# A change to a kernel

A Trainium2 kernel in raw Bass. Each change is traced through the code before it is run; then its result is given, and at the end why.

## The inputs

The reference program's inputs, by name, type and shape:

~~~text
x: float32 [625, 1024]
src: int32 [20000]
dst: int32 [20000]
edge_type_2: int32 [20000]
L0_gnn_ln_weight: float32 [1024]
L0_gnn_W_rel: float32 [2, 1024, 286]
L0_gnn_W_root: float32 [1024, 286]
L0_gnn_conv_bias: float32 [286]
L0_gnn_wo_weight: float32 [286, 1024]
L0_ffn_rW: float32 [1024, 8]
L0_ffn_rb: float32 [8]
L0_ffn_W1: float32 [8, 1024, 256]
L0_ffn_b1: float32 [8, 256]
L0_ffn_W2: float32 [8, 256, 1024]
L0_ffn_b2: float32 [8, 1024]
L0_ffn_sW1: float32 [2, 1024, 256]
L0_ffn_sb1: float32 [2, 256]
L0_ffn_sW2: float32 [2, 256, 1024]
L0_ffn_sb2: float32 [2, 1024]
~~~

## The kernel

This version passes the check below. Parts that the changes do not touch are left out, as marked.

~~~python
import concourse.bass as bass
from concourse import mybir
from contextlib import ExitStack
F32 = mybir.dt.float32
F32R = mybir.dt.float32r
F16 = mybir.dt.float16
I32 = mybir.dt.int32
U32 = mybir.dt.uint32
ALU = mybir.AluOpType
ACT = mybir.ActivationFunctionType
AX = mybir.AxisListType
class Tally:
    def __init__(self, sem):
        self.sem, self.n, self.off = sem, 0, 0
    def mark(self, ins):
        ins.then_inc(self.sem, 1)
        self.n += 1
        return self.n + self.off
    def now(self):
        return self.n + self.off
def window_regs(eng, win, NW, at, G):
    first = eng.value_load(win[0:1, bass.ds(at, 1)], min_val=0, max_val=G - 1)
    number = eng.value_load(win[0:1, bass.ds(NW + at, 1)], min_val=1, max_val=G)
    before = eng.value_load(win[0:1, bass.ds(2 * NW + at, 1)], min_val=0, max_val=NW * G)
    return first, number, before
def program(nc, x, src, dst, rel, ln_w, w_rel, w_root, conv_b, wo, rw, rb, w1, b1, w2, b2, sw1, sb1, sw2, sb2, out):
    N, D = x.shape
    E = src.shape[0]
    R, _, F = w_rel.shape
    NE, _, HID = w1.shape
    NS = sw1.shape[0]
    NX = NE + NS
    P = 128
    T = -(-N // P)
    rows = [min(P, N - t * P) for t in range(T)]
    KD = D // P
    KH = HID // P
    NP = 628
    NL = NP // 2
    CE = 125
    CG = 4
    EG = CG * CE
    G = E // EG
    assert G * EG == E
    KEYS = R * N
    WK = 126
    WD = WK // R
    NW = -(-KEYS // WK)
    ND = NW * WD
    NSRC = N + 1
    NSL = NSRC // 2
    FK = 96
    KF = -(-F // FK)
    frows = [min(FK, F - k * FK) for k in range(KF)]
    DH = D // 2
    ctx = ExitStack()
    with ctx:
        def sb(name, shape, dt=F32):
            return ctx.enter_context(nc.sbuf_tensor(name, shape, dt))
        def sem(name):
            return ctx.enter_context(nc.semaphore(name))
        xt = sb("xt", [P, 2, KD, NP], F32R)
        y_acc = sb("y_acc", [P, T, D])
        ident = sb("ident", [P, P])
        W_REL, W_ROOT, W_O = R * KD * F, KD * F, KF * D
        UNIT = KD * HID
        assert UNIT == KH * D
        arena_r = sb("arena_r", [P, 8 * UNIT + 4 * KH * NP], F32R)
        at = 0
        def cut(n):
            nonlocal at
            at += n
            return arena_r[:, at - n:at]
        rel_hl = [cut(W_REL).rearrange("p (r k f) -> p r k f", r=R, k=KD) for _ in range(2)]
# ... lines 75 to 78 left out
        at = 0
# ... lines 80 to 88 left out
        a_t = big[:, 0:T * R * ND].rearrange("p (s r d) -> p s r d", s=T, r=R)
        wb = big[:, 0:NX * NP].rearrange("p (e n) -> p e n", e=NX)
        SLOT = KD * F
        raw = sb("raw", [P, 2 * SLOT])
        slot = [raw[:, i * SLOT:(i + 1) * SLOT] for i in range(2)]
        h_rel = raw[:, 0:T * R * F].rearrange("p (t r f) -> p t r f", t=T, r=R)
        cnt_sb = [raw[0:WK, 2 * SLOT - (u + 1) * NSRC:2 * SLOT - u * NSRC] for u in range(2)]
        assert T * R * F + 2 * NSRC <= 2 * SLOT
        work = sb("work", [P, 2 * D])
        src_i = work[0:G, 0:EG].bitcast(I32)
        key_f = work[0:G, EG:2 * EG]
        src_f = work[0:G, 2 * EG:3 * EG]
        key_hot = [work[0:CE, c * (WK // 2):(c + 1) * (WK // 2)].bitcast(F16) for c in range(CG)]
        hot_at = CG * WK // 2
        src_hot = [work[0:CE, hot_at + c * NSL:hot_at + (c + 1) * NSL].bitcast(F16) for c in range(CG)]
# ... lines 104 to 107 left out
        iota = late[:, 0:NW * WK // 2].bitcast(F16)
        b2_sb = late[0:NX, :]
        mid = sb("mid", [P, 3 * F])
        z_sb, m_sb, e_sb = (mid[:, i * F:(i + 1) * F] for i in range(3))
        w_t = mid[0:NX, 0:NP]
        key_t = mid[0:CE, 0:CG * G].rearrange("p (j g) -> p j g", j=CG)
        src_t = mid[0:CE, CG * G:2 * CG * G].rearrange("p (j g) -> p j g", j=CG)
        diag = mid[0:WK, 2 * CG * G:2 * CG * G + WK]
# ... lines 116 to 123 left out
        b1_t = sb("b1_t", [P, NX * KH])
# ... lines 125 to 127 left out
        rstd = sb("rstd", [P, T])
        minus_half = sb("minus_half", [P, 1])
        rstd_1 = sb("rstd_1", [P, T])
        nmr = sb("nmr", [P, T])
# ... lines 132 to 140 left out
        win = sb("win", [1, 3 * NW], I32)
        cnt = sb("cnt", [WK, 2])
        inv = sb("inv", [WK, 2])
# ... lines 144 to 153 left out
        w_sb = sb("w_sb", [P, T, NX])
        ps = [ctx.enter_context(nc.psum_tensor(f"ps{i}", [P, 2, 512], F32)) for i in range(4)]
        def ps_rows(n):
            return ps[n % 2 if n < T else 1][:, :, :].rearrange("p a (b c) -> p (a b) c", c=P)
# ... lines 158 to 162 left out
        s_b2 = sem("s_b2")
        s_raw = [sem(f"s_raw{i}") for i in range(2)]
        s_const = sem("s_const")
        s_hi = sem("s_hi")
        s_lo = sem("s_lo")
# ... lines 168 to 172 left out
        s_rt = sem("s_rt")
        s_win = sem("s_win")
# ... lines 175 to 179 left out
        s_xh = sem("s_xh")
# ... lines 181 to 183 left out
        s_xlo = sem("s_xlo")
        s_hot = [sem(f"s_hot{u}") for u in range(2)]
        s_used = [sem(f"s_used{u}") for u in range(2)]
        s_c = sem("s_c")
        s_cs = sem("s_cs")
        s_dgc = sem("s_dgc")
        s_dg = sem("s_dg")
        s_ct = sem("s_ct")
        s_at = sem("s_at")
        s_h = sem("s_h")
        s_hs = sem("s_hs")
        s_agg = sem("s_agg")
        s_m = sem("s_m")
# ... lines 197 to 200 left out
        s_ylo = sem("s_ylo")
# ... lines 202 to 205 left out
        s_b1t = sem("s_b1t")
        s_bt = sem("s_bt")
# ... lines 208 to 211 left out
        s_gd = sem("s_gd")
        s_ge = sem("s_ge")
        s_w = sem("s_w")
        s_wt = sem("s_wt")
        s_wts = sem("s_wts")
# ... lines 217 to 219 left out
        f_g = sem("f_g")
# ... lines 221 to 226 left out
        NG = 5
        NPAIR = NX // 2
        NRP = NE // 2
        def unit(pair, u):
            return NG + 4 * pair + u
        def w_slot(u):
            return (NG + u) % 2
# ... lines 234 to 236 left out
            def load_x(t):
                sp.dma_start(y_acc[0:rows[t], t, :], x[t * P:t * P + rows[t], :]).then_inc(s_x[t], 16)
            def raw_free(n):
                if not isinstance(n, int) or n >= 2:
                    sp.wait_ge(s_lo, n - 1)
# ... lines 242 to 264 left out
            def load_pair(w1s, w2s, pair):
                for u in range(4):
                    raw_free(unit(pair, u))
                    s = w_slot(u)
                    if u < 2:
                        sp.dma_start(slot[s][:, 0:UNIT].rearrange("p (k n) -> p k n", k=KD),
                                     w1s(u)).then_inc(s_raw[s], 16)
                    else:
                        sp.dma_start(slot[s][:, 0:UNIT].rearrange("p (k n) -> p k n", k=KH),
                                     w2s(u - 2)).then_inc(s_raw[s], 16)
# ... lines 275 to 285 left out
        N_CONST = 14
        def kf2(v, n):
            return v.rearrange("p (k n) -> p k n", k=n)
        gnn_units = [(kf2(slot[0], KD), rel_hl[0][:, 0], rel_hl[1][:, 0]),
                     (kf2(slot[1], KD), rel_hl[0][:, 1], rel_hl[1][:, 1]),
                     (kf2(slot[0], KD), root_hl[0], root_hl[1]),
                     (kf2(slot[1][0:FK, 0:2 * D], 2), wo_hl[0][0:FK, 0:2], wo_hl[1][0:FK, 0:2]),
                     (slot[0][0:frows[2], 0:D], wo_hl[0][0:frows[2], 2], wo_hl[1][0:frows[2], 2])]
        @block.gpsimd
        def _(pool):
# ... lines 296 to 320 left out
            own = Tally(s_p)
            pool.wait_ge(s_const, N_CONST)
            def row_scale(t, n):
                r = rows[t]
                pool.wait_ge(s_mv, n + 1)
                own.mark(pool.tensor_scalar(rstd[0:r, t:t + 1], mv[0:r, t, 1:2], 1.0, 1e-5, ALU.mult, ALU.add))
                pool.wait_ge(s_p, own.n)
                own.mark(pool.tensor_tensor(rstd[0:r, t:t + 1], rstd[0:r, t:t + 1], minus_half[0:r, :], ALU.pow))
                pool.wait_ge(s_p, own.n)
                own.mark(pool.tensor_scalar(rstd_1[0:r, t:t + 1], rstd[0:r, t:t + 1], 1.0, 1.0, ALU.mult, ALU.add))
                pool.tensor_scalar(nmr[0:r, t:t + 1], mv[0:r, t, 0:1], rstd[0:r, t:t + 1], -1.0,
                                   ALU.mult, ALU.mult).then_inc(s_ln, 1)
            row_scale(0, 0)
            for t in range(T):
                r = rows[t]
                if t + 1 < T:
                    row_scale(t + 1, t + 1)
                pool.wait_ge(s_h0, t + 1)
                own.mark(pool.tensor_scalar(rms[0:r, t:t + 1], sumsq[0:r, t:t + 1], 1.0 / D, 1e-6,
                                            ALU.mult, ALU.add))
                pool.wait_ge(s_p, own.n)
                pool.tensor_tensor(rms[0:r, t:t + 1], rms[0:r, t:t + 1], minus_half[0:r, :],
                                   ALU.pow).then_inc(s_rms, 1)
            for n, (raw_v, hi_v, lo_v) in enumerate(gnn_units):
                pool.wait_ge(s_hi, n + 1)
                pool.tensor_tensor(lo_v, raw_v, hi_v.bitcast(F32), ALU.subtract).then_inc(s_lo, 1)
            for t in range(T):
                row_scale(t, T + t)
        def unit_views(u):
            raw_v = slot[w_slot(u)][:, 0:UNIT]
            if u < 2:
                return [kf2(raw_v, KD)] + [w[:, u] for w in w1_hl]
            return [kf2(raw_v, KH)] + [w[:, u - 2] for w in w2_hl]
        def block_of(b):
            return b // 2, b % 2
        @block.scalar
        def _(act):
            v = Tally(s_a)
            for to, frm in ((dst_i, dst), (rel_i, rel), (src_i, src)):
                act.dma_start(to, frm.rearrange("(p e) -> p e", e=EG)).then_inc(s_edge, 16)
            act.dma_start(b1_rows[0:NE * KH, :], b1.rearrange("e (m p) -> (e m) p", p=P)).then_inc(s_b1, 16)
            act.dma_start(b1_rows[NE * KH:NX * KH, :], sb1.rearrange("e (m p) -> (e m) p", p=P)).then_inc(s_b1, 16)
            def split_rows(t, n):
                act.wait_ge(s_xr, n + 1)
                act.activation(xt[:, 0, :, t * P:t * P + rows[t]],
                               ps_rows(n)[:, :, 0:rows[t]], ACT.Copy).then_inc(s_xhi, 1)
            for s in range(T + 1):
                if s < T:
                    t, r = s, rows[s]
                    act.wait_ge(s_ln, t + 1)
# ... lines 371 to 375 left out
                    act.wait_ge(s_a, v.n)
                    act.activation(xn[t % 2][0:r, :], h0[t % 2][0:r, :], ACT.Square,
                                   accum_out=sumsq[0:r, t:t + 1]).then_inc(s_h0, 1)
                    act.activation(y_acc[0:r, t, :], y_acc[0:r, t, :], ACT.Identity,
                                   bias=nmr[0:r, t:t + 1], scale=rstd_1[0:r, t:t + 1]).then_inc(s_xh, 1)
                if s >= 1:
                    split_rows(s - 1, s - 1)
            for n, (raw_v, hi_v, lo_v) in enumerate(gnn_units):
                act.wait_ge(s_raw[n % 2], 16 * (n // 2 + 1))
                act.activation(hi_v, raw_v, ACT.Copy).then_inc(s_hi, 1)
            act.wait_ge(s_small, 32)
            act.activation(rw_hl[:, :, 0, :], rw_sb[:, :, :], ACT.Copy).then_inc(s_rw, 1)
            act.wait_ge(s_bt, 1)
            act.activation(b1_t[:, :], ps[2][:, 1, 0:NX * KH], ACT.Copy).then_inc(s_b1t, 1)
            act.activation(ident_r[:, :], ident[:, :], ACT.Copy).then_inc(s_b1t, 1)
            act.wait_ge(s_n, T)
            act.wait_ge(s_lo, NG)
            def window_out(w):
                act.wait_ge(s_ct, w + 2)
                act.activation(a_t[:, 0:T - 1, :, w * WD:(w + 1) * WD],
                               ps[2][:, 0, 0:(T - 1) * WK].rearrange("p (s d r) -> p s r d", s=T - 1, r=R),
                               ACT.Copy)
                act.activation(a_t[0:rows[-1], T - 1, :, w * WD:(w + 1) * WD],
                               ps[2][0:rows[-1], 1, 0:WK].rearrange("p (d r) -> p r d", r=R),
                               ACT.Copy).then_inc(s_at, 1)
            for i in range(NW // 2):
                for u in range(2):
                    w = 2 * i + u
                    act.wait_ge(s_c, w + 1)
                    act.wait_ge(s_ct, 2 * i + 1)
                    act.activation(cnt_sb[u].rearrange("p (a n) -> p a n", a=2), ps[u][0:WK, :, 0:NSL], ACT.Copy,
                                   accum_out=cnt[:, u:u + 1]).then_inc(s_cs, 1)
                window_out(2 * i)
                act.wait_ge(s_h, i + 1)
                act.activation(h_rel[0:rows[i], i], ps[3][0:rows[i], :, 0:F], ACT.Copy).then_inc(s_hs, 1)
                window_out(2 * i + 1)
            for s in range(T + 4):
                if s < T:
                    r = rows[s]
                    act.wait_ge(s_m, s + 1)
                    act.activation(e_sb[0:r, :], m_sb[0:r, :], ACT.Exp).then_inc(s_e, 1)
                t = s - 1
# ... lines 418 to 436 left out
            def split_hi(pair, u):
                n = unit(pair, u)
                raw_v, hi_v, _ = unit_views(u)
                act.wait_ge(s_raw[w_slot(u)], 16 * ((n - w_slot(u)) // 2 + 1) if isinstance(pair, int)
                            else 16 * ((NG + u - w_slot(u)) // 2 + 1) + 32 * pair)
                if u < 2:
                    act.wait_ge(f_h, 2 * KH * pair)
                else:
                    act.wait_ge(f_y, 2 * T * pair)
                act.activation(hi_v, raw_v, ACT.Copy).then_inc(s_hi, 1)
            def hidden(pair, q, first_expert):
                hq = 2 * KH * pair + q
                act.wait_ge(f_h, hq + 1)
                act.wait_ge(f_lo, hq - 1) if not isinstance(hq, int) or hq >= 1 else None
                e = first_expert + q // KH
                col = b1_t[:, bass.ds(e * KH + q % KH, 1)] if not isinstance(e, int) else \
                    b1_t[:, e * KH + q % KH:e * KH + q % KH + 1]
                act.activation(g_sb[q % 2].rearrange("p (a n) -> p a n", a=2), ps[q % 2][:, :, 0:NL],
                               ACT.Gelu, bias=col).then_inc(f_g, 1)
            def hidden_hi(pair, q):
                hq = 2 * KH * pair + q
                act.wait_ge(f_m, hq + 1)
                act.wait_ge(f_y, 2 * T * pair)
                act.activation(ht_hl[0][:, q, :], g_sb[q % 2], ACT.Copy).then_inc(f_hi, 1)
# ... lines 461 to 483 left out
            def wb_copy(e):
                act.wait_ge(s_wb, e + 1)
                act.activation(wb[:, e, 0:N + 1], ps[2 + e % 2][:, :, :].rearrange("p a n -> p (a n)")[:, 0:N + 1],
                               ACT.Copy).then_inc(s_wbs, 1)
# ... lines 488 to 494 left out
        def _(dve):
            v = Tally(s_v)
            def step(ins):
                v.mark(ins)
                dve.wait_ge(s_v, v.n)
# ... lines 500 to 507 left out
            def stats(t, n, ready, value):
                r = rows[t]
                dve.wait_ge(ready, value)
                for h in range(2):
                    v.mark(dve.bn_stats(st[0:r, h, :], y_acc[0:r, t, h * 512:(h + 1) * 512]))
                dve.wait_ge(s_v, v.n)
                dve.bn_aggr(mv[0:r, t, :], st[0:r, :, :]).then_inc(s_mv, 1)
                dve.wait_ge(s_mv, n + 1)
            def split_rows_lo(t, n):
                dve.wait_ge(s_xhi, n + 1)
                cols = slice(t * P, t * P + rows[t])
                dve.tensor_tensor(xt[:, 1, :, cols], ps_rows(n)[:, :, 0:rows[t]],
                                  xt[:, 0, :, cols].bitcast(F32), ALU.subtract).then_inc(s_xlo, 1)
            def ranges():
                dve.wait_ge(s_kt, 1)
                dve.tensor_copy(key_t, ps[2][0:CE, 0, 0:CG * G].rearrange("p (j g) -> p j g", j=CG))
                step(dve.tensor_copy(src_t, ps[2][0:CE, 0, CG * G:2 * CG * G].rearrange("p (j g) -> p j g", j=CG)))
                kmin, kmax = ps[3][0:NW, 0, 0:G], ps[3][0:NW, 0, G:2 * G]
                step(dve.tensor_scalar(act_a, kmax, first_key[:, :], None, ALU.is_ge))
                step(dve.scalar_tensor_tensor(act_a, kmin, last_key[:, :], act_a, ALU.is_le, ALU.mult))
                step(dve.tensor_tensor(act_b, act_a, down, ALU.mult))
                step(dve.tensor_tensor(act_a, act_a, up, ALU.mult))
                step(dve.tensor_reduce(rng[:, 0:1], act_b, AX.X, ALU.max))
                step(dve.tensor_reduce(rng[:, 1:2], act_a, AX.X, ALU.max))
                step(dve.tensor_scalar(rng[:, 2:3], rng[:, 0:1], -1.0, float(G), ALU.mult, ALU.add))
                step(dve.tensor_scalar(rng[:, 2:3], rng[:, 2:3], float(G - 1), None, ALU.min))
                step(dve.tensor_tensor(rng[:, 3:4], rng[:, 1:2], rng[:, 2:3], ALU.subtract))
                dve.tensor_scalar(rng[:, 3:4], rng[:, 3:4], 1.0, None, ALU.max).then_inc(s_rng, 1)
            for s in range(T + 2):
# ... lines 537 to 539 left out
                if 0 <= t < T:
# ... lines 541 to 544 left out
                    dve.scalar_tensor_tensor(xn[t % 2][0:r, :], h0[t % 2][0:r, :], rms[0:r, t:t + 1],
                                             lnw_row[0:r, :], ALU.mult, ALU.mult).then_inc(s_n, 1)
                t = s - 2
                if 0 <= t < T:
                    split_rows_lo(t, t)
                if s == 0:
                    ranges()
            dve.wait_ge(s_rt, 1)
            dve.tensor_copy(win[:, :], ps[3][0:1, 1, 0:3 * NW]).then_inc(s_win, 1)
            dve.wait_ge(s_win, 1)
            with dve.Fori(0, NW // 2) as i:
                for u in range(2):
                    first, number, before = window_regs(dve, win, NW, 2 * i + u, G)
                    with dve.Fori(0, number) as j:
                        group = nc.s_assert_within(
                            first + j, 0, G - 1, skip_runtime_bounds_check_because=
                            "first + number is the end of the window's range, at most G whatever the keys are")
                        for h in range(2):
                            dve.wait_ge(s_used[h], before + j + 1)
                            for c in (2 * h, 2 * h + 1):
                                dve.tensor_scalar(key_hot[c], iota[0:CE, bass.ds(2 * WK * i + WK * u, WK)],
                                                  key_t[:, c, bass.ds(group, 1)], None, ALU.is_equal)
                                ins = dve.tensor_scalar(src_hot[c], iota[0:CE, 0:NSRC],
                                                        src_t[:, c, bass.ds(group, 1)], None, ALU.is_equal)
                            ins.then_inc(s_hot[h], 1)
                for u in range(2):
                    dve.wait_ge(s_cs, 2 * i + u + 1)
                    dve.wait_ge(s_ct, 2 * i + u + 1)
                    base = 2 * (2 * i + u)
                    dve.tensor_scalar(cnt[:, u:u + 1], cnt[:, u:u + 1], 1.0, None, ALU.max).then_inc(s_dgc, 1)
                    dve.wait_ge(s_dgc, base + 1)
                    dve.reciprocal(inv[:, u:u + 1], cnt[:, u:u + 1]).then_inc(s_dgc, 1)
                    dve.wait_ge(s_dgc, base + 2)
                    dve.tensor_scalar(diag, ident[0:WK, 0:WK], inv[:, u:u + 1], None,
                                      ALU.mult).then_inc(s_dg, 1)
            dve.wait_ge(s_rw, 1)
            dve.tensor_tensor(rw_hl[:, :, 1, :], rw_sb[:, :, :], rw_hl[:, :, 0, :].bitcast(F32),
                              ALU.subtract).then_inc(s_rw, 1)
            for s in range(T + 5):
                if s < T:
# ... lines 585 to 588 left out
                    step(dve.tensor_tensor(z_sb[0:r, :], ps[2 + s % 2][0:r, 0, 0:F], bias_row[0:r, :], ALU.add))
                    dve.tensor_scalar(m_sb[0:r, :], z_sb[0:r, :], 0.0, None, ALU.min).then_inc(s_m, 1)
                    step(dve.tensor_scalar(z_sb[0:r, :], z_sb[0:r, :], 0.0, None, ALU.max))
                    dve.wait_ge(s_e, s + 1)
# ... lines 593 to 613 left out
            def split_lo(pair, u):
                raw_v, hi_v, lo_v = unit_views(u)
                dve.wait_ge(s_hi, unit(pair, u) + 1)
                dve.tensor_tensor(lo_v, raw_v, hi_v.bitcast(F32), ALU.subtract).then_inc(s_lo, 1)
# ... lines 618 to 648 left out
            def hidden_scale(pair, q, e):
                hq = 2 * KH * pair + q
                dve.wait_ge(f_g, hq + 1)
                if e is None:
                    dve.tensor_scalar(g_sb[q % 2], g_sb[q % 2], 1.0 / NS, None, ALU.mult).then_inc(f_m, 1)
                else:
                    row = wb[:, bass.ds(e + q // KH, 1), :].rearrange("p a n -> p (a n)") \
                        if not isinstance(e, int) else wb[:, e + q // KH, :]
                    dve.tensor_tensor(g_sb[q % 2], g_sb[q % 2], row, ALU.mult).then_inc(f_m, 1)
            def hidden_lo(pair, q):
                hq = 2 * KH * pair + q
                dve.wait_ge(f_hi, hq + 1)
                dve.tensor_tensor(ht_hl[1][:, q, :], g_sb[q % 2], ht_hl[0][:, q, :].bitcast(F32),
                                  ALU.subtract).then_inc(f_lo, 1)
            def add_block(pair, b):
                t, h = block_of(b)
                n = 2 * T * pair + b
                dve.wait_ge(f_y, n + 1)
                dve.wait_ge(f_acc, n - 2 * T + 1) if not isinstance(pair, int) or pair > 0 else None
                dve.tensor_tensor(y_acc[0:rows[t], t, h * DH:(h + 1) * DH], y_acc[0:rows[t], t, h * DH:(h + 1) * DH],
                                  ps[2 + b % 4 // 2][0:rows[t], b % 2, :], ALU.add).then_inc(f_acc, 1)
            def pair_dve(pair, e, last):
# ... lines 671 to 681 left out
                    hidden_lo(pair, q)
                if e is None:
                    dve.wait_ge(s_wt, 1)
                    dve.tensor_copy(w_t[:, 0:N], ps[2][0:NX, :, :].rearrange("p a n -> p (a n)")[:, 0:N]) \
                       .then_inc(s_wts, 1)
                for b in range(2 * T):
                    add_block(pair, b)
# ... lines 689 to 699 left out
        def _(pe):
            def hilo(out_ap, parts, start=True, stop=True):
                n = 3 * len(parts)
                k = 0
                for (lh, ll), (rh, rl) in parts:
                    for a, b in ((lh, rh), (lh, rl), (ll, rh)):
                        ins = pe.matmul(out_ap, a, b, start=start and k == 0, stop=stop and k == n - 1)
                        k += 1
                return ins
            for primed in (*s_used, s_ct):
                pe.sem_inc(primed, 1)
            pe.wait_ge(s_const, N_CONST)
            pe.wait_ge(s_kf, 1)
            for n, v in enumerate((key_f, src_f)):
# ... lines 714 to 720 left out
            pe.wait_ge(s_b1, 32)
            pe.transpose(ps[2][:, 1, 0:NX * KH], b1_rows[:, :], ident[0:NX * KH, 0:NX * KH]).then_inc(s_bt, 1)
            def rows_t(source, ready, t, n):
                pe.wait_ge(ready, t + 1)
                if n >= 2:
                    pe.wait_ge(s_xlo, n - 1 if n < T else n)
                for k in range(KD):
                    ins = pe.transpose(ps_rows(n)[:, k, 0:rows[t]], source[t % 2][0:rows[t], k * P:(k + 1) * P],
                                       ident[0:rows[t], 0:rows[t]])
                ins.then_inc(s_xr, 1)
# ... lines 731 to 733 left out
            pe.matmul(ps[3][0:1, 1, 0:NW], rng[:, 2:3], ident[0:NW, 0:NW], start=True, stop=True)
            pe.matmul(ps[3][0:1, 1, NW:2 * NW], rng[:, 3:4], ident[0:NW, 0:NW], start=True, stop=True)
            pe.matmul(ps[3][0:1, 1, 2 * NW:3 * NW], rng[:, 3:4], tri[:, :], start=True, stop=True).then_inc(s_rt, 1)
            for t in range(2, T):
                rows_t(xn, s_n, t, t)
            pe.wait_ge(s_b1t, 1)
            pe.wait_ge(s_win, 1)
            pe.wait_ge(s_xlo, T)
            def window_counts(w):
                first, number, before = window_regs(pe, win, NW, w, G)
                u = w % 2
                if w >= 2:
                    pe.wait_ge(s_cs, w - 1)
                for a in range(2):
                    pe.matmul(ps[u][0:WK, a, 0:NSL], zeros[:, 0:WK], zeros[:, 0:NSL],
                              start=True, stop=False)
                with pe.Fori(0, number) as j:
                    for h in range(2):
                        pe.wait_ge(s_hot[h], before + j + 1)
                        for c in (2 * h, 2 * h + 1):
                            for a in range(2):
                                ins = pe.matmul(ps[u][0:WK, a, 0:NSL], key_hot[c],
                                                src_hot[c][:, a * NSL:(a + 1) * NSL], start=False, stop=False)
                        ins.then_inc(s_used[h], 1)
                for a in range(2):
                    ins = pe.matmul(ps[u][0:WK, a, 0:NSL], zeros[:, 0:WK], zeros[:, 0:NSL],
                                    start=False, stop=True)
                ins.then_inc(s_c, 1)
            def window_transpose(w):
                pe.wait_ge(s_dg, w + 1)
                if w >= 1:
                    pe.wait_ge(s_at, w)
                for s in range(T):
                    ins = pe.matmul(ps[2][0:rows[s], s // 4, (s % 4) * WK:(s % 4 + 1) * WK],
                                    cnt_sb[w % 2][:, s * P:s * P + rows[s]], diag, start=True, stop=True)
                ins.then_inc(s_ct, 1)
            def project(t, r):
                cols = slice(t * P, t * P + rows[t])
                return hilo(ps[3][0:rows[t], r, 0:F],
                            [((xt[:, 0, k, cols], xt[:, 1, k, cols]), (rel_hl[0][:, r, k], rel_hl[1][:, r, k]))
                             for k in range(KD)])
            for i in range(NW // 2):
                window_counts(2 * i)
                if i == 0:
                    pe.wait_ge(s_lo, R)
                else:
                    pe.wait_ge(s_hs, i)
                project(i, 0)
                window_counts(2 * i + 1)
                window_transpose(2 * i)
                project(i, 1).then_inc(s_h, 1)
                window_transpose(2 * i + 1)
            def aggregate(t):
                pe.wait_ge(s_ylo, t - 1) if t >= 2 else None
                cols = slice(t * P, t * P + rows[t])
                o = ps[2 + t % 2][0:rows[t], 0, 0:F]
                hilo(o, [((xt[:, 0, k, cols], xt[:, 1, k, cols]), (root_hl[0][:, k], root_hl[1][:, k]))
                         for k in range(KD)], stop=False)
                for r in range(R):
                    for s in range(T):
                        ins = pe.matmul(o, a_t[0:rows[s], s, r, cols], h_rel[0:rows[s], s, r, :],
                                        start=False, stop=(r == R - 1 and s == T - 1))
                ins.then_inc(s_agg, 1)
            pe.wait_ge(s_lo, NG)
            pe.wait_ge(s_at, NW)
            pe.wait_ge(s_hs, T)
            for s in range(T + 4):
                if s < T:
                    aggregate(s)
                t = s - 1
                if 0 <= t < T:
                    pe.wait_ge(s_y, t + 1)
                    for k in range(KF):
                        ins = pe.transpose(ps[2 + t % 2][0:frows[k], 1, k * P:k * P + rows[t]],
                                           z_sb[0:rows[t], k * FK:k * FK + frows[k]], ident[0:rows[t], 0:rows[t]])
                    ins.then_inc(s_yt, 1)
                t = s - 2
                if 0 <= t < T:
                    pe.wait_ge(s_ylo, t + 1)
                    if t >= 1:
                        pe.wait_ge(s_x2, t)
# ... lines 815 to 832 left out
            def up_expert(pair, e):
                pe.wait_ge(s_lo, unit(pair, e) + 1)
                for m in range(KH):
                    q = KH * e + m
                    hq = 2 * KH * pair + q
                    if not isinstance(pair, int) or hq >= 2:
                        pe.wait_ge(f_g, hq - 1)
                    for a in range(2):
                        ins = hilo(ps[q % 2][:, a, 0:NL],
                                   [((w1_hl[0][:, e, k, m * P:(m + 1) * P], w1_hl[1][:, e, k, m * P:(m + 1) * P]),
                                     (xt[:, 0, k, a * NL:(a + 1) * NL], xt[:, 1, k, a * NL:(a + 1) * NL]))
                                    for k in range(KD)])
                    ins.then_inc(f_h, 1)
            def down_pair(pair, bias):
                def part(b, experts, start, stop):
                    t, h = block_of(b)
                    cols = slice(t * P, t * P + rows[t])
                    return hilo(ps[2 + b % 4 // 2][0:rows[t], b % 2, :],
                                [((ht_hl[0][:, KH * e + m, cols], ht_hl[1][:, KH * e + m, cols]),
                                  (w2_hl[0][:, e, m, h * DH:(h + 1) * DH], w2_hl[1][:, e, m, h * DH:(h + 1) * DH]))
                                 for e in experts for m in range(KH)], start=start, stop=stop)
                def opened(b):
                    n = 2 * T * pair + b
                    if not isinstance(n, int) or n >= 4:
                        pe.wait_ge(f_acc, n - 1 if b < 2 else n - 3)
                    if bias:
                        t, h = block_of(b)
                        pe.matmul(ps[2 + b % 4 // 2][0:rows[t], b % 2, :], w_t[:, t * P:t * P + rows[t]],
                                  b2_sb[:, h * DH:(h + 1) * DH], start=True, stop=False)
                    return not bias
                pe.wait_ge(s_lo, unit(pair, 2) + 1)
                pe.wait_ge(f_lo, 2 * KH * pair + KH)
                for b in range(4):
                    part(b, (0,), opened(b), False)
                pe.wait_ge(s_lo, unit(pair, 3) + 1)
                pe.wait_ge(f_lo, 2 * KH * pair + 2 * KH)
                for b in range(2 * T):
                    if b < 4:
                        ins = part(b, (1,), False, True)
                    else:
                        ins = part(b, (0, 1), opened(b), True)
                    ins.then_inc(f_y, 1)
            def pair_pe(pair):
                up_expert(pair, 0)
                up_expert(pair, 1)
                down_pair(pair, False)
# ... lines 879 to 882 left out
                                   g_t[:, t * P:t * P + rows[t]], ident[0:2 * NE, 0:2 * NE])
            ins.then_inc(s_g, 1)
            up_expert(0, 1)
            pe.wait_ge(s_w, 1)
            for t in range(T):
                ins = pe.transpose(ps[2][:, :, :].rearrange("p a n -> p (a n)")[0:NX, t * P:t * P + rows[t]],
                                   w_sb[0:rows[t], t, :], ident[0:rows[t], 0:rows[t]])
            ins.then_inc(s_wt, 1)
            pe.wait_ge(s_wts, 1)
            pe.wait_ge(s_b2, 32)
            down_pair(0, True)
            pe.wait_ge(s_wr, 1)
            pe.wait_ge(s_b1t, 2)
            for e in range(NE):
                if e < 2:
# ... lines 898 to 911 left out
INS = ["x", "src", "dst", "edge_type_2", "L0_gnn_ln_weight", "L0_gnn_W_rel", "L0_gnn_W_root", "L0_gnn_conv_bias",
       "L0_gnn_wo_weight", "L0_ffn_rW", "L0_ffn_rb", "L0_ffn_W1", "L0_ffn_b1", "L0_ffn_W2", "L0_ffn_b2",
       "L0_ffn_sW1", "L0_ffn_sb1", "L0_ffn_sW2", "L0_ffn_sb2"]
def kernel(**inputs):
# ... lines 916 to 920 left out
    for name in INS:
        a = np.ascontiguousarray(inputs[name])
        arrays[f"in_{name}"] = a
        args.append(nc.dram_tensor(f"in_{name}", a.shape, mybir.dt.from_np(a.dtype), kind="ExternalInput").ap())
    out = nc.dram_tensor("out", inputs["x"].shape, F32, kind="ExternalOutput").ap()
# ... lines 926 to 928 left out
~~~

## The check

Each version is built for the chip and then run in the instruction-level simulator with its race detector on. The run must end, and the outputs must be finite and agree with the reference within bounds. A version can fail by a data race, a semaphore race, a deadlock, NaN or inf, wrong values, a read of memory that it has not written, or a refusal by the build. The simulator fills memory that was never written with NaN and refuses most reads of bytes that still belong to an earlier tile.

## Change 1, to the kernel above

~~~diff
--- before.py
+++ after.py
@@ -91,9 +91,11 @@
         SLOT = KD * F
         raw = sb("raw", [P, 2 * SLOT])
         slot = [raw[:, i * SLOT:(i + 1) * SLOT] for i in range(2)]
-        h_rel = raw[:, 0:T * R * F].rearrange("p (t r f) -> p t r f", t=T, r=R)
+        h_at = {0: SLOT - 2 * R * F, 1: SLOT - R * F, 2: 0, 3: SLOT, 4: R * F}
+        assert T == len(h_at) and 4 * R * F <= SLOT and SLOT - 2 * R * F >= D
+        h_rel = [raw[:, h_at[t]:h_at[t] + R * F].rearrange("p (r f) -> p r f", r=R) for t in range(T)]
         cnt_sb = [raw[0:WK, 2 * SLOT - (u + 1) * NSRC:2 * SLOT - u * NSRC] for u in range(2)]
-        assert T * R * F + 2 * NSRC <= 2 * SLOT
+        assert R * F + 2 * NSRC <= SLOT
         work = sb("work", [P, 2 * D])
         src_i = work[0:G, 0:EG].bitcast(I32)
         key_f = work[0:G, EG:2 * EG]
@@ -186,7 +188,6 @@
         s_used = [sem(f"s_used{u}") for u in range(2)]
         s_c = sem("s_c")
         s_cs = sem("s_cs")
-        s_dgc = sem("s_dgc")
         s_dg = sem("s_dg")
         s_ct = sem("s_ct")
         s_at = sem("s_at")
@@ -327,9 +328,15 @@
                 pool.wait_ge(s_p, own.n)
                 own.mark(pool.tensor_tensor(rstd[0:r, t:t + 1], rstd[0:r, t:t + 1], minus_half[0:r, :], ALU.pow))
                 pool.wait_ge(s_p, own.n)
-                own.mark(pool.tensor_scalar(rstd_1[0:r, t:t + 1], rstd[0:r, t:t + 1], 1.0, 1.0, ALU.mult, ALU.add))
+                if n < T:
+                    own.mark(pool.tensor_scalar(rstd_1[0:r, t:t + 1], rstd[0:r, t:t + 1], 1.0, 1.0,
+                                                ALU.mult, ALU.add))
                 pool.tensor_scalar(nmr[0:r, t:t + 1], mv[0:r, t, 0:1], rstd[0:r, t:t + 1], -1.0,
                                    ALU.mult, ALU.mult).then_inc(s_ln, 1)
+            def unit_lo(n):
+                raw_v, hi_v, lo_v = gnn_units[n]
+                pool.wait_ge(s_hi, n + 1)
+                pool.tensor_tensor(lo_v, raw_v, hi_v.bitcast(F32), ALU.subtract).then_inc(s_lo, 1)
             row_scale(0, 0)
             for t in range(T):
                 r = rows[t]
@@ -341,9 +348,14 @@
                 pool.wait_ge(s_p, own.n)
                 pool.tensor_tensor(rms[0:r, t:t + 1], rms[0:r, t:t + 1], minus_half[0:r, :],
                                    ALU.pow).then_inc(s_rms, 1)
-            for n, (raw_v, hi_v, lo_v) in enumerate(gnn_units):
-                pool.wait_ge(s_hi, n + 1)
-                pool.tensor_tensor(lo_v, raw_v, hi_v.bitcast(F32), ALU.subtract).then_inc(s_lo, 1)
+                if t in (1, 2):
+                    unit_lo(t - 1)
+            for n in range(2, NG):
+                unit_lo(n)
+            for t in range(T):
+                r = rows[t]
+                pool.tensor_scalar(y_acc[0:r, t, :], y_acc[0:r, t, :], rstd_1[0:r, t:t + 1], nmr[0:r, t:t + 1],
+                                   ALU.mult, ALU.add).then_inc(s_xh, 1)
             for t in range(T):
                 row_scale(t, T + t)
         def unit_views(u):
@@ -351,6 +363,10 @@
             if u < 2:
                 return [kf2(raw_v, KD)] + [w[:, u] for w in w1_hl]
             return [kf2(raw_v, KH)] + [w[:, u - 2] for w in w2_hl]
+        def h_bank(t):
+            return 2 if t == 1 else 3
+        def projected(w):
+            return (2 + w // R, w % R) if w < R * (T - 2) else (None, None)
         def block_of(b):
             return b // 2, b % 2
         @block.scalar
@@ -364,6 +380,14 @@
                 act.wait_ge(s_xr, n + 1)
                 act.activation(xt[:, 0, :, t * P:t * P + rows[t]],
                                ps_rows(n)[:, :, 0:rows[t]], ACT.Copy).then_inc(s_xhi, 1)
+            def unit_hi(n):
+                raw_v, hi_v, _ = gnn_units[n]
+                act.wait_ge(s_raw[n % 2], 16 * (n // 2 + 1))
+                act.activation(hi_v, raw_v, ACT.Copy).then_inc(s_hi, 1)
+            def h_out(t):
+                act.wait_ge(s_h, t + 1)
+                act.wait_ge(s_lo, 3 if t < 2 else NG)
+                act.activation(h_rel[t][0:rows[t]], ps[h_bank(t)][0:rows[t], :, 0:F], ACT.Copy).then_inc(s_hs, 1)
             for s in range(T + 1):
                 if s < T:
                     t, r = s, rows[s]
@@ -376,39 +400,43 @@
                     act.wait_ge(s_a, v.n)
                     act.activation(xn[t % 2][0:r, :], h0[t % 2][0:r, :], ACT.Square,
                                    accum_out=sumsq[0:r, t:t + 1]).then_inc(s_h0, 1)
-                    act.activation(y_acc[0:r, t, :], y_acc[0:r, t, :], ACT.Identity,
-                                   bias=nmr[0:r, t:t + 1], scale=rstd_1[0:r, t:t + 1]).then_inc(s_xh, 1)
                 if s >= 1:
                     split_rows(s - 1, s - 1)
-            for n, (raw_v, hi_v, lo_v) in enumerate(gnn_units):
-                act.wait_ge(s_raw[n % 2], 16 * (n // 2 + 1))
-                act.activation(hi_v, raw_v, ACT.Copy).then_inc(s_hi, 1)
+                if s in (1, 2, 4):
+                    unit_hi(min(s - 1, 2))
+                if s == 2:
+                    act.wait_ge(s_bt, 1)
+                    act.activation(b1_t[:, :], ps[2][:, 1, 0:NX * KH], ACT.Copy).then_inc(s_b1t, 1)
+            h_out(0)
+            unit_hi(3)
+            h_out(1)
+            unit_hi(4)
             act.wait_ge(s_small, 32)
             act.activation(rw_hl[:, :, 0, :], rw_sb[:, :, :], ACT.Copy).then_inc(s_rw, 1)
-            act.wait_ge(s_bt, 1)
-            act.activation(b1_t[:, :], ps[2][:, 1, 0:NX * KH], ACT.Copy).then_inc(s_b1t, 1)
             act.activation(ident_r[:, :], ident[:, :], ACT.Copy).then_inc(s_b1t, 1)
             act.wait_ge(s_n, T)
-            act.wait_ge(s_lo, NG)
+            act.wait_ge(s_lo, 4)
             def window_out(w):
-                act.wait_ge(s_ct, w + 2)
+                act.wait_ge(s_ct, w + 1)
                 act.activation(a_t[:, 0:T - 1, :, w * WD:(w + 1) * WD],
                                ps[2][:, 0, 0:(T - 1) * WK].rearrange("p (s d r) -> p s r d", s=T - 1, r=R),
                                ACT.Copy)
                 act.activation(a_t[0:rows[-1], T - 1, :, w * WD:(w + 1) * WD],
                                ps[2][0:rows[-1], 1, 0:WK].rearrange("p (d r) -> p r d", r=R),
                                ACT.Copy).then_inc(s_at, 1)
-            for i in range(NW // 2):
-                for u in range(2):
-                    w = 2 * i + u
-                    act.wait_ge(s_c, w + 1)
-                    act.wait_ge(s_ct, 2 * i + 1)
-                    act.activation(cnt_sb[u].rearrange("p (a n) -> p a n", a=2), ps[u][0:WK, :, 0:NSL], ACT.Copy,
-                                   accum_out=cnt[:, u:u + 1]).then_inc(s_cs, 1)
-                window_out(2 * i)
-                act.wait_ge(s_h, i + 1)
-                act.activation(h_rel[0:rows[i], i], ps[3][0:rows[i], :, 0:F], ACT.Copy).then_inc(s_hs, 1)
-                window_out(2 * i + 1)
+            for w in range(NW):
+                u = w % 2
+                act.wait_ge(s_c, w + 1)
+                if w >= 2:
+                    act.wait_ge(s_ct, w - 1)
+                act.activation(cnt_sb[u].rearrange("p (a n) -> p a n", a=2), ps[u][0:WK, :, 0:NSL], ACT.Copy,
+                               accum_out=cnt[:, u:u + 1]).then_inc(s_cs, 1)
+                if w >= 1:
+                    window_out(w - 1)
+                t, r = projected(w)
+                if t is not None and r == R - 1:
+                    h_out(t)
+            window_out(NW - 1)
             for s in range(T + 4):
                 if s < T:
                     r = rows[s]
@@ -552,31 +580,33 @@
             dve.wait_ge(s_rt, 1)
             dve.tensor_copy(win[:, :], ps[3][0:1, 1, 0:3 * NW]).then_inc(s_win, 1)
             dve.wait_ge(s_win, 1)
-            with dve.Fori(0, NW // 2) as i:
-                for u in range(2):
-                    first, number, before = window_regs(dve, win, NW, 2 * i + u, G)
-                    with dve.Fori(0, number) as j:
-                        group = nc.s_assert_within(
-                            first + j, 0, G - 1, skip_runtime_bounds_check_because=
-                            "first + number is the end of the window's range, at most G whatever the keys are")
-                        for h in range(2):
-                            dve.wait_ge(s_used[h], before + j + 1)
-                            for c in (2 * h, 2 * h + 1):
-                                dve.tensor_scalar(key_hot[c], iota[0:CE, bass.ds(2 * WK * i + WK * u, WK)],
-                                                  key_t[:, c, bass.ds(group, 1)], None, ALU.is_equal)
-                                ins = dve.tensor_scalar(src_hot[c], iota[0:CE, 0:NSRC],
-                                                        src_t[:, c, bass.ds(group, 1)], None, ALU.is_equal)
-                            ins.then_inc(s_hot[h], 1)
-                for u in range(2):
-                    dve.wait_ge(s_cs, 2 * i + u + 1)
-                    dve.wait_ge(s_ct, 2 * i + u + 1)
-                    base = 2 * (2 * i + u)
-                    dve.tensor_scalar(cnt[:, u:u + 1], cnt[:, u:u + 1], 1.0, None, ALU.max).then_inc(s_dgc, 1)
-                    dve.wait_ge(s_dgc, base + 1)
-                    dve.reciprocal(inv[:, u:u + 1], cnt[:, u:u + 1]).then_inc(s_dgc, 1)
-                    dve.wait_ge(s_dgc, base + 2)
-                    dve.tensor_scalar(diag, ident[0:WK, 0:WK], inv[:, u:u + 1], None,
-                                      ALU.mult).then_inc(s_dg, 1)
+            def window_hots(w):
+                first, number, before = window_regs(dve, win, NW, w, G)
+                with dve.Fori(0, number) as j:
+                    group = nc.s_assert_within(
+                        first + j, 0, G - 1, skip_runtime_bounds_check_because=
+                        "first + number is the end of the window's range, at most G whatever the keys are")
+                    for h in range(2):
+                        dve.wait_ge(s_used[h], before + j + 1)
+                        for c in (2 * h, 2 * h + 1):
+                            dve.tensor_scalar(key_hot[c], iota[0:CE, w * WK:(w + 1) * WK],
+                                              key_t[:, c, bass.ds(group, 1)], None, ALU.is_equal)
+                            ins = dve.tensor_scalar(src_hot[c], iota[0:CE, 0:NSRC],
+                                                    src_t[:, c, bass.ds(group, 1)], None, ALU.is_equal)
+                        ins.then_inc(s_hot[h], 1)
+            def window_diag(w):
+                u = w % 2
+                dve.wait_ge(s_cs, w + 1)
+                step(dve.tensor_scalar(cnt[:, u:u + 1], cnt[:, u:u + 1], 1.0, None, ALU.max))
+                step(dve.reciprocal(inv[:, u:u + 1], cnt[:, u:u + 1]))
+                if w >= 1:
+                    dve.wait_ge(s_ct, w)
+                dve.tensor_scalar(diag, ident[0:WK, 0:WK], inv[:, u:u + 1], None, ALU.mult).then_inc(s_dg, 1)
+            for w in range(NW):
+                window_hots(w)
+                if w >= 1:
+                    window_diag(w - 1)
+            window_diag(NW - 1)
             dve.wait_ge(s_rw, 1)
             dve.tensor_tensor(rw_hl[:, :, 1, :], rw_sb[:, :, :], rw_hl[:, :, 0, :].bitcast(F32),
                               ALU.subtract).then_inc(s_rw, 1)
@@ -682,7 +712,7 @@
                     hidden_lo(pair, q)
                 if e is None:
                     dve.wait_ge(s_wt, 1)
-                    dve.tensor_copy(w_t[:, 0:N], ps[2][0:NX, :, :].rearrange("p a n -> p (a n)")[:, 0:N]) \
+                    dve.tensor_copy(w_t[:, 0:N], ps[0][0:NX, :, :].rearrange("p a n -> p (a n)")[:, 0:N]) \
                        .then_inc(s_wts, 1)
                 for b in range(2 * T):
                     add_block(pair, b)
@@ -706,8 +736,8 @@
                         ins = pe.matmul(out_ap, a, b, start=start and k == 0, stop=stop and k == n - 1)
                         k += 1
                 return ins
-            for primed in (*s_used, s_ct):
-                pe.sem_inc(primed, 1)
+            for used in s_used:
+                pe.sem_inc(used, 1)
             pe.wait_ge(s_const, N_CONST)
             pe.wait_ge(s_kf, 1)
             for n, v in enumerate((key_f, src_f)):
@@ -734,10 +764,23 @@
             pe.matmul(ps[3][0:1, 1, 0:NW], rng[:, 2:3], ident[0:NW, 0:NW], start=True, stop=True)
             pe.matmul(ps[3][0:1, 1, NW:2 * NW], rng[:, 3:4], ident[0:NW, 0:NW], start=True, stop=True)
             pe.matmul(ps[3][0:1, 1, 2 * NW:3 * NW], rng[:, 3:4], tri[:, :], start=True, stop=True).then_inc(s_rt, 1)
+            def project(t, r):
+                cols = slice(t * P, t * P + rows[t])
+                return hilo(ps[h_bank(t)][0:rows[t], r, 0:F],
+                            [((xt[:, 0, k, cols], xt[:, 1, k, cols]), (rel_hl[0][:, r, k], rel_hl[1][:, r, k]))
+                             for k in range(KD)])
             for t in range(2, T):
                 rows_t(xn, s_n, t, t)
-            pe.wait_ge(s_b1t, 1)
-            pe.wait_ge(s_win, 1)
+                if t < 4:
+                    pe.wait_ge(s_xlo, t - 1)
+                    if t == 2:
+                        pe.wait_ge(s_win, 1)
+                        pe.wait_ge(s_lo, R)
+                    else:
+                        pe.wait_ge(s_b1t, 1)
+                    for r in range(R):
+                        ins = project(t - 2, r)
+                    ins.then_inc(s_h, 1)
             pe.wait_ge(s_xlo, T)
             def window_counts(w):
                 first, number, before = window_regs(pe, win, NW, w, G)
@@ -767,31 +810,29 @@
                     ins = pe.matmul(ps[2][0:rows[s], s // 4, (s % 4) * WK:(s % 4 + 1) * WK],
                                     cnt_sb[w % 2][:, s * P:s * P + rows[s]], diag, start=True, stop=True)
                 ins.then_inc(s_ct, 1)
-            def project(t, r):
-                cols = slice(t * P, t * P + rows[t])
-                return hilo(ps[3][0:rows[t], r, 0:F],
-                            [((xt[:, 0, k, cols], xt[:, 1, k, cols]), (rel_hl[0][:, r, k], rel_hl[1][:, r, k]))
-                             for k in range(KD)])
-            for i in range(NW // 2):
-                window_counts(2 * i)
-                if i == 0:
-                    pe.wait_ge(s_lo, R)
+            for w in range(NW):
+                window_counts(w)
+                if w == 0:
+                    pe.wait_ge(s_hs, 2)
                 else:
-                    pe.wait_ge(s_hs, i)
-                project(i, 0)
-                window_counts(2 * i + 1)
-                window_transpose(2 * i)
-                project(i, 1).then_inc(s_h, 1)
-                window_transpose(2 * i + 1)
+                    window_transpose(w - 1)
+                t, r = projected(w)
+                if t is not None:
+                    pe.wait_ge(s_hs, t)
+                    ins = project(t, r)
+                    if r == R - 1:
+                        ins.then_inc(s_h, 1)
+            window_transpose(NW - 1)
             def aggregate(t):
-                pe.wait_ge(s_ylo, t - 1) if t >= 2 else None
+                if t >= 2:
+                    pe.wait_ge(s_m, t - 1)
                 cols = slice(t * P, t * P + rows[t])
                 o = ps[2 + t % 2][0:rows[t], 0, 0:F]
                 hilo(o, [((xt[:, 0, k, cols], xt[:, 1, k, cols]), (root_hl[0][:, k], root_hl[1][:, k]))
                          for k in range(KD)], stop=False)
                 for r in range(R):
                     for s in range(T):
-                        ins = pe.matmul(o, a_t[0:rows[s], s, r, cols], h_rel[0:rows[s], s, r, :],
+                        ins = pe.matmul(o, a_t[0:rows[s], s, r, cols], h_rel[s][0:rows[s], r, :],
                                         start=False, stop=(r == R - 1 and s == T - 1))
                 ins.then_inc(s_agg, 1)
             pe.wait_ge(s_lo, NG)
@@ -803,6 +844,8 @@
                 t = s - 1
                 if 0 <= t < T:
                     pe.wait_ge(s_y, t + 1)
+                    if t >= 2:
+                        pe.wait_ge(s_ylo, t - 1)
                     for k in range(KF):
                         ins = pe.transpose(ps[2 + t % 2][0:frows[k], 1, k * P:k * P + rows[t]],
                                            z_sb[0:rows[t], k * FK:k * FK + frows[k]], ident[0:rows[t], 0:rows[t]])
@@ -855,22 +898,30 @@
                     n = 2 * T * pair + b
                     if not isinstance(n, int) or n >= 4:
                         pe.wait_ge(f_acc, n - 1 if b < 2 else n - 3)
-                    if bias:
-                        t, h = block_of(b)
-                        pe.matmul(ps[2 + b % 4 // 2][0:rows[t], b % 2, :], w_t[:, t * P:t * P + rows[t]],
-                                  b2_sb[:, h * DH:(h + 1) * DH], start=True, stop=False)
-                    return not bias
+                    return True
                 pe.wait_ge(s_lo, unit(pair, 2) + 1)
                 pe.wait_ge(f_lo, 2 * KH * pair + KH)
                 for b in range(4):
                     part(b, (0,), opened(b), False)
+                if bias:
+                    pe.wait_ge(s_w, 1)
+                    pe.wait_ge(f_g, 2 * KH)
+                    for t in range(T):
+                        ins = pe.transpose(ps[0][:, :, :].rearrange("p a n -> p (a n)")
+                                           [0:NX, t * P:t * P + rows[t]],
+                                           w_sb[0:rows[t], t, :], ident[0:rows[t], 0:rows[t]])
+                    ins.then_inc(s_wt, 1)
                 pe.wait_ge(s_lo, unit(pair, 3) + 1)
                 pe.wait_ge(f_lo, 2 * KH * pair + 2 * KH)
                 for b in range(2 * T):
-                    if b < 4:
-                        ins = part(b, (1,), False, True)
-                    else:
-                        ins = part(b, (0, 1), opened(b), True)
+                    ins = part(b, (1,) if b < 4 else (0, 1), b >= 4 and opened(b), not bias)
+                    if bias:
+                        t, h = block_of(b)
+                        if b == 0:
+                            pe.wait_ge(s_wts, 1)
+                            pe.wait_ge(s_b2, 32)
+                        ins = pe.matmul(ps[2 + b % 4 // 2][0:rows[t], b % 2, :], w_t[:, t * P:t * P + rows[t]],
+                                        b2_sb[:, h * DH:(h + 1) * DH], start=False, stop=True)
                     ins.then_inc(f_y, 1)
             def pair_pe(pair):
                 up_expert(pair, 0)
@@ -883,13 +934,6 @@
                                    g_t[:, t * P:t * P + rows[t]], ident[0:2 * NE, 0:2 * NE])
             ins.then_inc(s_g, 1)
             up_expert(0, 1)
-            pe.wait_ge(s_w, 1)
-            for t in range(T):
-                ins = pe.transpose(ps[2][:, :, :].rearrange("p a n -> p (a n)")[0:NX, t * P:t * P + rows[t]],
-                                   w_sb[0:rows[t], t, :], ident[0:rows[t], 0:rows[t]])
-            ins.then_inc(s_wt, 1)
-            pe.wait_ge(s_wts, 1)
-            pe.wait_ge(s_b2, 32)
             down_pair(0, True)
             pe.wait_ge(s_wr, 1)
             pe.wait_ge(s_b1t, 2)
~~~

### Trace

1. The diff in order, facts only.
 - `h_rel` becomes five views at `h_at` in `raw`; the asserts change.
 - `s_dgc` is dropped.
 - Pool: `rstd_1` only for `n < T`; `unit_lo(0)` and `unit_lo(1)` move into the row loop; Pool takes over the `y_acc` scaling with `s_xh`.
 - `h_bank` and `projected` are new.
 - Act: `unit_hi` at `s in (1, 2, 4)`, `b1_t` copy at `s == 2`, `h_out` added, window loop flattened, `s_ct` waits lowered by one.
 - DVE: the window loop is unrolled into `window_hots(w)` and `window_diag(w)`, on `s_ct`, `s_cs`, `s_dg`, `s_v`; `w_t` is read from `ps[0]`.
 - PE: the `s_ct` priming is removed; `project(0)` and `project(1)` move into the `rows_t` loop, with waits on `s_xlo`, `s_win`, `s_lo`, `s_b1t`; window loop flattened; `aggregate` waits `s_m`; a `s_ylo` wait is added before the z transposes; the `w_sb` transposes move into `down_pair` on `ps[0]`; the bias matmul goes last in its group.

2. Sizes. `wb[:, e, 0:N + 1]` fits NP=628, and 2 halves of 314 suggest N=627, T=5, D=1024 (two `bn_stats` of 512), KD=8, R=2. KEYS=1254, so NW=10. `slot[1][0:FK, 0:2 * D]` needs 8F of at least 2048, and KF=3 caps F at 288; F=286 fits. SLOT=2288, R*F=572. The asserts: 4*572=2288 <= 2288; 2288-1144=1144 >= 1024; with N=627, 572+1256=1828 <= 2288. All hold.

3. Does any `h_rel` view meet a live weight? Views: t0 [1144,1716), t1 [1716,2288), t2 [0,572), t3 [2288,2860), t4 [572,1144). With N=627, `cnt_sb` takes [3320,4576). Unit 4 uses `slot[0][0:frows[2], 0:D]`, columns [0,1024). `h_out(0)` and `h_out(1)` wait `s_lo` 3, so units 0 and 2 have been consumed from slot 0, and unit 4 is disjoint. t2 to t4 wait `s_lo` NG. `cnt_sb` waits `s_lo` 4, after unit 3. The layout is disjoint in time and space.

4. Pool's new scaling reads `rstd_1` and `nmr`, both written by Pool. `rstd_1` is counted on `s_p`, and the later `pool.wait_ge(s_p, own.n)` after each rms step covers it. `nmr` increments `s_ln`; Act waits `s_ln` t+1 before `s_h0` t+1, and Pool waits `s_h0` 5 before the scaling loop. That also puts Act's reads of `y_acc` before the write, because Square follows a wait on `s_a`. The operands are SBUF only, as the Trainium skill's GPSIMD engine page requires. The waiters on `s_xh` are in left-out lines; five increments remain.

5. Pool against Act on the split units. Pool at t=1 waits `s_h0` 2, finishes rms(1), then waits `s_hi` 1. Act at s=1 raises `s_h0` to 2, waits `s_xr` 1, then runs `unit_hi(0)`. rms(0) is already out, so `s_xr` 1 can come. Pool at t=2 issues `row_scale(3, 3)`, rms(2), then needs `s_hi` 2, which Act gives at s=2 after `s_xr` 2. No cycle among these.

6. PE's new waits. Lines 731 to 733 are left out; the loop `for t in range(2, T)` starting at 2 implies rows 0 and 1 are transposed before it. First trip, t=2: `rows_t(xn, s_n, 2, 2)` waits `s_n` 3 and `s_xlo` 1, then raises `s_xr` to 3. Then `pe.wait_ge(s_xlo, 1)`, and `pe.wait_ge(s_win, 1)`, before `rows_t` for t=3 is issued. The purpose is visible: `project(0, 1)` writes `ps[3]` bank 1, where the three `s_rt` matmuls left the window table.

7. Who raises `s_win`, and when? The printed line is `dve.tensor_copy(win[:, :], ps[3][0:1, 1, 0:3 * NW]).then_inc(s_win, 1)`. It stands after `dve.wait_ge(s_rt, 1)`, at the indentation of `for s in range(T + 2):`, so it is issued only once that loop has ended. The diff's DVE hunk keeps those lines as context and moves nothing in front of them. Only `ranges()` runs inside, at s=0.

8. What does the DVE loop need to end? At s, `t = s - 2` and `split_rows_lo(t, t)` waits `s_xhi` t+1. By hand:
 - s=2: t=0, `s_xhi` 1, available.
 - s=4: t=2, `s_xhi` 3; Act's `split_rows(2, 2)` waits `s_xr` 3, available from `rows_t` of t=2.
 - s=5: t=3, `s_xhi` 4; Act's `split_rows(3, 3)`, run at Act's s=4, waits `s_xr` 4.
 - s=6: t=4, `s_xhi` 5, wanting `s_xr` 5.
 `s_xr` 4 comes from `rows_t(xn, s_n, 3, 3)` on PE, which sits behind `pe.wait_ge(s_win, 1)`.

9. Can anything open the ring? PE holds at `s_win` 1; DVE holds at `s_xhi` 4; Act holds at `s_xr` 4; PE owes `s_xr` 4. PE's queue may pull weight loads ahead according to the TensorE page, but matmuls and transposes keep program order, and a wait ahead of them gates them. `s_win` is raised on one printed line and is not primed: the priming loop touches only `s_used`. Before the change, PE waited `s_win` after all of `rows_t` for t=2 to 4, so the DVE loop could drain first; the move made the wait precede what DVE depends on.

10. The rest, briefly. Window flow with `s_ct` starting at 0: `window_transpose(w)` gives w+1, `window_out(w)` waits w+1, `window_diag(w)` waits w, and the `cnt_sb` copy waits w-1 for w >= 2; these agree. `aggregate(t)` waits `s_m` t-1, after z was read from the same bank by a `step`. The bias matmul with `start=False, stop=True` follows the group's opening one on the same region. The `ps[0]` transposes wait `f_g` 2*KH, past both experts' reads. None of these is reached in the run.

11. Weighing: the asserts pass, and the moves in steps 3 to 5 close. The ring PE, DVE, Act, PE rests on printed lines, does not depend on timing, and is met before the window loop starts. The forecast is a hang with PE at `s_win` and DVE in its fourth `split_rows_lo`.

Verdict before the run: it deadlocks (chance of passing: 3 in 100).

### Result

The version deadlocked.

~~~text
DeadlockException: Deadlock detected!
simulate(): machine quiescent with 23 timeline(s) still parked — deadlock:
  core 0 I-213: parked on SemWait { wait: SyncWait { sync_type: semaphore, id: 113, ant_name: Some("s_hi"), wait_mode: sem_ge_imm, wait_value: Some(3), wait_reg: None }, receive_overhead_ns: 35 }
  core 0 I-2223: parked on SemWait { wait: SyncWait { sync_type: semaphore, id: 121, ant_name: Some("s_win"), wait_mode: sem_ge_imm, wait_value: Some(1), wait_reg: None }, receive_overhead_ns: 12 }
  core 0 I-299: parked on SemWait { wait: SyncWait { sync_type: semaphore, id: 129, ant_name: Some("s_xr"), wait_mode: sem_ge_imm, wait_value: Some(4), wait_reg: None }, receive_overhead_ns: 8 }
[cut]
~~~

## Trying a fix

Steps 6 to 9 found this fault. `s_win` at 1 (I-2223) is PE's wait, `s_xr` at 4 (I-299) Act's in `split_rows(3, 3)`, and `s_hi` at 3 (I-213) Pool's in `unit_lo(2)`. The DVE entry is in the cut part. The window table must be copied before `split_rows_lo(3, 3)`.

~~~diff
--- before.py
+++ after.py
@@ -578,6 +578,7 @@
                 if s == 0:
                     ranges()
-            dve.wait_ge(s_rt, 1)
-            dve.tensor_copy(win[:, :], ps[3][0:1, 1, 0:3 * NW]).then_inc(s_win, 1)
+                if s == 3:
+                    dve.wait_ge(s_rt, 1)
+                    dve.tensor_copy(win[:, :], ps[3][0:1, 1, 0:3 * NW]).then_inc(s_win, 1)
             dve.wait_ge(s_win, 1)
             def window_hots(w):
~~~

At the end of `s == 3` DVE has issued what gives `s_n` 3 and `s_xlo` 2. PE raises `s_rt` before its trip t=2, so the copy can run and `project(0, r)` still writes after it. `s_win` keeps one increment. The new wait could only stall if lines 731 to 733 need a later DVE step, which is unlikely. The larger risk is a hidden fault: `down_pair` now writes `ps[2]` and `ps[3]` before `s_w`, beside left-out gating lines. Chance of passing: 72 in 100.

The patched version failed with a data race.

~~~text
PsumBankConflict: PSUM bank conflict (core 0): PE WRITE(ps3) and the earlier DVE READ(ps3) both use PSUM bank 6, partitions 0-31, and nothing orders them: the earlier instruction is DVE instruction #545 and engine PE is only synchronized with DVE instructions through #534. Two engines may not access one 2048-byte PSUM bank within the same 32-partition quadrant at the same time, reads included and whether or not their bytes overlap (here partitions 0-112 on DVE and 0-127 on PE): the bank is one single-ported RAM per partition and the hardware does not arbitrate. On trn2 the NEFF runs to completion and NRT reports TRAINIUM_NC_ERROR_TYPE_PSUM_COLLISION (NRT_EXEC_COMPLETED_WITH_ERR, code 1004), a colliding read can return corrupted data and a colliding Activation or DVE write is mostly dropped; measured for every pairing of a PE write, an Activation read or write and a DVE read or write in one block, clean across quadrants and across banks. Order the two with a semaphore wait, or put them on different banks. (neuron-cc's scheduler fences such pairs, in a pass concourse does not run; Tile
~~~

### A second try, on top of the first

The first fault is gone, and one that it hid shows. Bank 6 is `ps[3]` bank 0. Before the change PE waited `s_w` 1 before `down_pair(0, True)`. The change moved that wait behind `for b in range(4)`, whose `part(2, (0,), ...)` writes `ps[3]` bank 0 on 128 partitions. PE has then waited only `s_lo` and `f_lo` at `KH`, likely DVE #534. Read #545 on partitions 0-112 is likely the last row tile's gate read behind `s_g`, in left-out lines: no printed DVE read ahead of the shared pair fits tile 4 in `ps[3]`. The message is cut after that pair. A repair must put the gate's completion before the first block. `s_w` did that before, covers `ps[2]` too, and leaves the transposes and bias matmuls in their new places.

~~~diff
--- before.py
+++ after.py
@@ -903,8 +903,9 @@
                 pe.wait_ge(s_lo, unit(pair, 2) + 1)
                 pe.wait_ge(f_lo, 2 * KH * pair + KH)
+                if bias:
+                    pe.wait_ge(s_w, 1)
                 for b in range(4):
                     part(b, (0,), opened(b), False)
                 if bias:
-                    pe.wait_ge(s_w, 1)
                     pe.wait_ge(f_g, 2 * KH)
                     for t in range(T):
~~~

The first write of the shared pair to `ps[2]` or `ps[3]` now follows `s_w`, hence the gate reads from which `w_sb` is made. No new ring is expected: the version before the change also waited `s_w` straight after `up_expert(0, 1)`. No count changes. What remains is a further unordered access in left-out lines, or one in the later reuse of `ps[0]`, which `s_wts` appears to cover. Chance of passing: 80 in 100.

The patched version passed the check.

The run confirms that both patches together pass the check; the patched version was not run on a chip. The early `win` copy cures the deadlock. Waiting for `s_w` orders the bank accesses but adds more order than needed: the first four blocks of `down_pair(0, True)` no longer overlap the rest of the gate's arithmetic. The second try's "must put the gate's completion before the first block" asks too much: only the conflicting read has to be complete. A narrower wait would follow the gate's last PSUM read, whose place is left out; that the gate is the reader remains a guess. "PE has then waited only `s_lo` and `f_lo`" omits `pe.wait_ge(f_g, hq - 1)` in `up_expert`.

## Why change 1 failed

The deciding rule comes from the code: a wait must not precede what its own raiser needs. Before the change, PE's `s_win` wait stood after all `rows_t`, so the late copy was harmless. A chip would hang too (not run): the skill's page on hangs names unsatisfiable semaphore waits as a cause.

The second fault falls under another rule, from the Trainium skill's PSUM page: two engines must not access one bank in one quadrant at the same time, reads included, so a semaphore has to order them. Before the change the `s_w` and `s_wts` waits in front of `down_pair(0, True)` gave that order.

The trace in hindsight. The deciding steps 6 to 9 hold, and the first run prints two of the three waits in that ring. Step 5 stopped at `s_hi` 2, so the Pool wait on `s_hi` 3 was not foreseen, though it follows from `unit_hi(2)` at s=4. Step 1's "`s_ct` waits lowered by one" is inexact: the wait before the `cnt_sb` copy falls by two for even w from 2 on, from `2 * i + 1` to `w - 1`, and is gone for w of 0 and 1.

Step 10 did not weigh that the diff takes `pe.wait_ge(s_w, 1)` and `pe.wait_ge(s_wts, 1)` from in front of the first blocks of `down_pair(0, True)` in `ps[2]` and `ps[3]`. The first try's run reached a bank conflict in `ps[3]`, and the patched version, with `s_w` waited there again, passed. That fits this gap, although the DVE read itself is in left-out lines.

Guesses or left-out lines carry parts of step 2 (N=627), step 4 (what Act reads before Square) and step 6 (rows 0 and 1). The partitions 0-112 in the second message point to a last row tile of 113 rows, so to N=625 in place of 627; NW=10 and the asserts come out the same. Step 3's "disjoint in time and space" does not treat later weight loads into `raw`, whose guards are partly left out; the passing run reports no race there.

To carry over. When a wait is moved within one engine's program, look both ways. If it moves earlier, list every wait in front of its raiser on the other engine; none may need work now queued behind the moved wait. If it moves later, list every access that it used to order, PSUM banks included, and see that some wait still orders each one that can conflict.
